# A change to a kernel

A Trainium2 kernel in Tile. Each change is traced through the code before it is run; then its result is given, and at the end why.

## The inputs

From the reference program:

~~~python
kernel_name = 'mk_cond_seq_d4_seqx_r4_2796f5'
~~~

The reference program's inputs, by name, type and shape:

~~~text
x: float32 [4, 512, 288]
cond_1152: float32 [4, 288]
L0_cond_w_adaln: float32 [288, 1728]
L0_cond_b_adaln: float32 [1728]
L0_cond_w_qkv: float32 [288, 864]
L0_cond_b_qkv: float32 [864]
L0_cond_w_proj: float32 [288, 288]
L0_cond_b_proj: float32 [288]
L0_cond_w_gate: float32 [288, 4]
L0_cond_w1: float32 [4, 288, 1152]
L0_cond_b1: float32 [4, 1152]
L0_cond_w2: float32 [4, 1152, 288]
L0_cond_b2: float32 [4, 288]
L1_cond_W_qkv: float32 [288, 864]
L1_cond_b_qkv: float32 [864]
L1_cond_W_proj: float32 [288, 288]
L1_cond_b_proj: float32 [288]
L1_cond_W_fc1: float32 [288, 1152]
L1_cond_b_fc1: float32 [1152]
L1_cond_W_fc2: float32 [1152, 288]
L1_cond_b_fc2: float32 [288]
L1_cond_W_ada: float32 [288, 1728]
L1_cond_b_ada: float32 [1728]
L2_cond_qkv_w: float32 [288, 864]
L2_cond_qkv_b: float32 [864]
L2_cond_proj_w: float32 [288, 288]
L2_cond_proj_b: float32 [288]
L2_cond_fc1_w: float32 [288, 1152]
L2_cond_fc1_b: float32 [1152]
L2_cond_fc2_w: float32 [1152, 288]
L2_cond_fc2_b: float32 [288]
L2_cond_ada_w: float32 [288, 1728]
L2_cond_ada_b: float32 [1728]
L3_cond_qkv_w: float32 [288, 864]
L3_cond_qkv_b: float32 [864]
L3_cond_out_w: float32 [288, 288]
L3_cond_out_b: float32 [288]
L3_cond_w1: float32 [288, 1152]
L3_cond_b1: float32 [1152]
L3_cond_w2: float32 [1152, 288]
L3_cond_b2: float32 [288]
L3_cond_ada_w: float32 [288, 1728]
L3_cond_ada_b: float32 [1728]
~~~

## The kernel

This version passes the check below. Parts that the changes do not touch are left out, as marked.

~~~python
from contextlib import ExitStack
import numpy as np
import concourse.bass as bass
import concourse.tile as tile
from concourse import mybir
from concourse._compat import with_exitstack
from concourse.masks import make_identity
F32 = mybir.dt.float32
AF = mybir.ActivationFunctionType
ALU = mybir.AluOpType
AX = mybir.AxisListType
B, S, C = 4, 512, 288
NH, HD = 16, 18
NE = 4
FF = 4 * C
P = 128
KP = 96
NK = C // KP
HP = 32
HG = P // HP
NG = NH // HG
NT = B * S // P
TB = S // P
NF = FF // P
NL = 4
EPS = 1e-6
ONE = HD
SCALE = HD**-0.5
OVER_HEADS = 2
KF = 2
RC = C - KF * P
NR = 3
CX = KF * P + NR * RC
HO = HD + 1
UQ = 2 * HG * HO
NQ = NG * UQ
NQB = -(-NQ // P)
LEAD = 6
N_UNITS = B * NG
N_STEPS = N_UNITS * TB
ATT_GAPS = 2 * (LEAD + N_STEPS + 1)
MLP_GAPS = 2 * NF
BT = 2 * P
N_BLOCKS = 2 * B * S // BT + NE - 1
INSIDE = (44, 56)
RATE = 1.6
SLACK = 8
EARLY = 4
TRIOS = [[0, 1, 2], [3, 4, 5], [6, 7, 8]]
DUOS = [[0, 1], [2, 3], [4, 5], [6, 7], [8]]
@with_exitstack
def tile_dit_blocks(ctx: ExitStack, tc: tile.TileContext, x_in, cond_t, sel_den, sel_b, w_gate, layers, out):
    nc = tc.nc
    const = ctx.enter_context(tc.tile_pool(name="const", bufs=1))
    wpool = ctx.enter_context(tc.tile_pool(name="wpool", bufs=1))
    work = ctx.enter_context(tc.tile_pool(name="work", bufs=2))
    small = ctx.enter_context(tc.tile_pool(name="small", bufs=2))
    psum = ctx.enter_context(tc.tile_pool(name="psum", bufs=1, space=bass.MemoryType.PSUM))
    dram = ctx.enter_context(tc.tile_pool(name="dram", bufs=2, space=bass.MemoryType.DRAM))
    ctx.enter_context(tc.manual_schedule())
    banks = psum.tile([P, 8, 512], F32, name="banks")
    n_layers = len(layers)
    flow = {"now": 0, "turn": 0, "others": (6, 7), "credit": 0.0, "rate": 0.0}
    chain, beside = [], []
    ready = {}
    products, lanes, loads, spreads, casts, moves = [], [], [], [], [], []
    open_product, open_lane, open_load, open_spread, open_cast, open_move = [], [], [], [], [], []
    WAIT = "wait"
    class Whole(float):
        pass
    BANK = "bank"
    def mark(key, delay=1):
        ready[key] = flow["now"] + delay
    def other():
        flow["turn"] += 1
        free = flow["others"]
        return banks[:, free[flow["turn"] % len(free)], :]
    def task(where, due, reads, gen):
        where.append((due, reads, gen))
        where.sort(key=lambda item: item[0])
    def take(where, late_only, slack=0):
        for i, (due, reads, gen) in enumerate(where):
            if late_only and due + slack > flow["now"]:
                return None
            if all(ready.get(key, 1 << 30) <= flow["now"] for key in reads):
                return where.pop(i)
        return None
    def fill(where, started, us, slack=0):
        while True:
            if not started:
                item = take(where, us <= 0, slack)
                if item is None:
                    return us
                started.append(item)
            if us <= 0 and started[0][0] + slack > flow["now"]:
                return us
            try:
# ... lines 98 to 104 left out
    def fill_others():
        fill(lanes, open_lane, 1.0, SLACK)
        fill(moves, open_move, 1.0, SLACK)
        fill(loads, open_load, 1000.0)
        fill(spreads, open_spread, 1000.0)
        fill(casts, open_cast, 1000.0)
    def gap(us):
        flow["now"] += 1
        before = flow["turn"]
        wanted = any(item[1] for item in chain + beside)
        fill(products, open_product, 0.0 if wanted else us)
        used = flow["turn"] != before or bool(open_product)
        fill_others()
        if chain or beside:
            close_all()
            follow(used)
    def whole_products(us):
        flow["now"] += 1
        fill_others()
        flow["now"] += 1
        done = 0.0
        while True:
            if not open_product:
                item = take(products, done > us)
                if item is None:
                    break
                open_product.append(item)
            elif done > us and open_product[0][0] > flow["now"]:
                break
            took = close()
# ... lines 135 to 139 left out
    def follow(used):
        flow["credit"] = min(flow["credit"] + flow["rate"], 3.0)
        bank = [not used]
        def piece(item):
            if item[1]:
                if not bank[0]:
                    return False
                bank[0] = item[1] = False
            cost = next(item[0], None)
            if cost is None:
                (chain if item in chain else beside).remove(item)
                return False
            if cost is BANK:
                item[1] = True
                return piece(item)
            if cost is WAIT:
                return False
            flow["credit"] -= cost
            return True
        for item in beside + chain:
            if item[1]:
                piece(item)
        for item in list(beside):
            if not item[1]:
                go_on = piece(item)
                while go_on and flow["credit"] > 0:
                    go_on = piece(item)
        for item in list(chain):
            while flow["credit"] > 0 and piece(item):
                pass
    def rebase(start):
        for key in ready:
            ready[key] += start - flow["now"]
        flow["now"] = start
    def close():
        us = 0.0
# ... lines 176 to 186 left out
    def close_all():
        while open_product:
            if next(open_product[0][2], None) is None:
                open_product.pop()
    silu_c = const.tile([P, KF + 1, B], F32, name="silu_c")
    nc.sync.dma_start(silu_c[:, :KF, :], cond_t[: KF * P, :].rearrange("(k p) b -> p k b", p=P))
    nc.sync.dma_start(silu_c[:RC, KF, :], cond_t[KF * P :, :])
    x = const.tile([P, NT, C], F32, name="x")
    wg = const.tile([P, KF + 1, NE], F32, name="wg")
    ident = const.tile([P, P], F32, name="ident")
    make_identity(nc, ident)
    ones = const.tile([P, P], F32, name="ones")
    nc.gpsimd.memset(ones, 1.0)
    minus_half = const.tile([P, TB], F32, name="minus_half")
    nc.gpsimd.memset(minus_half, -0.5)
    mxs = [const.tile([P, TB, HG], F32, name=f"mx{i}") for i in range(2)]
    spreads_of = [const.tile([P, 2, S], F32, name=f"qk{i}") for i in range(4)]
    def clear():
        for t in spreads_of:
            nc.gpsimd.memset(t, 0.0)
        mark("cleared")
        yield 0.5
# ... lines 209 to 211 left out
    def load_attention(l):
        w, t = layers[l], w_att[l]
        wqk = wpool.tile([P, NK, NQ + C], F32, tag="wqk", name=f"wqk{l}")
# ... lines 215 to 218 left out
        else:
            src = w["wqk"].rearrange("(k p) s (h d) -> p k s h d", p=KP, d=HP)
            bias = w["bqk"].rearrange("(o j d) s g -> o s g j d", o=1, d=HP)
            t["wqk"] = wqk[:, :, :NQ]
            wv = t["wv"] = wqk[:, :, NQ:]
            def load_unit(g, queue):
                for s in range(2):
                    at = slice(g * UQ + s * HG * HO, g * UQ + (s + 1) * HG * HO)
                    for k in range(NK):
                        queue.dma_start(
                            wqk[:KP, k, at].rearrange("p (j d) -> p j d", d=HO),
                            src[:, k, s, g * HG : (g + 1) * HG, :HO],
                        )
                    queue.dma_start(
                        wqk[KP : KP + 1, NK - 1, at].rearrange("p (j d) -> p j d", d=HO), bias[:, s, g, :, :HO]
                    )
                mark(("loaded", l, g), 6)
            def load_values():
                nc.sync.dma_start(wv[:KP], w["wv"].rearrange("(k p) f -> p k f", p=KP))
                nc.sync.dma_start(wv[KP : KP + 1, NK - 1, :], w["bv"])
            def load_whole(n):
                whole = work.tile([P, NK * S], F32, tag="hm", bufs=4, name="whole").rearrange(
                    "p (g k s f) -> p g k s f", g=n, k=NK, s=2
                )
                rows = w["wqk"].rearrange("(k p) s (g f) -> p k s g f", p=KP, f=P)
                for g in range(n):
                    for s in range(2):
                        nc.sync.dma_start(whole[:KP, g, :, s, :], rows[:, :, s, g, :])
                        nc.sync.dma_start(
                            whole[KP : KP + 1, g, NK - 1, s, :], w["bqk"][:, s, g : g + 1].rearrange("p o -> o p")
                        )
                return whole
            t["load unit"], t["load values"], t["load whole"] = load_unit, load_values, load_whole
            if l > 0:
                for g in range(NG):
                    load_unit(g, nc.sync)
                    if g == 0:
                        load_values()
                    if l == OVER_HEADS + 1 and g < NG - 1:
                        for _ in range(5):
                            yield WAIT
        mark(("loaded", l), 6)
        yield 0.0
    def load_projection(l):
        w, t = layers[l], w_att[l]
        wp = wpool.tile([P, NG, C], F32, tag="wp", name=f"wp{l}")
        t["wp"] = wp
        if l == OVER_HEADS:
            nc.sync.dma_start(wp[:KP, :NK, :], w["wp"].rearrange("(k p) f -> p k f", p=KP))
            nc.sync.dma_start(wp[KP : KP + 1, NK - 1, :], w["bp"])
        else:
            nc.sync.dma_start(wp, w["wp"].rearrange("(g p) f -> p g f", p=P))
        mark(("projection", l), 6)
        yield 0.0
    def scale_queries(l, g):
        at = slice(g * UQ, g * UQ + HG * HO)
        for k in range(NK):
            q = w_att[l]["wqk"][: KP + (1 if k == NK - 1 else 0), k, at]
            nc.gpsimd.tensor_scalar_mul(q, q, SCALE)
        mark(("weights", l, g), 1 if l == 0 else 5)
        yield 0.2
    w_mlp = {}
    def load_rest(src, name):
        rest = wpool.tile([P, 3, P], F32, tag="w1r", bufs=2, name=f"w1r_{name}")
        rows = src.rearrange("o r (i j c) -> j r (o i) c", i=3, j=3)
        for j in range(3):
            nc.sync.dma_start(rest[j * RC : (j + 1) * RC], rows[j])
        return rest
    def load_mlp(l, e):
        w = layers[l]
        f = 3 * P
        t = w_mlp[l, e] = {"w1": [], "w2": []}
        for i in range(NF // 3):
            full = wpool.tile([P, KF, f], F32, tag="w1", bufs=4, name=f"w1_{l}_{e}_{i}")
            cols = slice(i * f, (i + 1) * f)
            nc.sync.dma_start(full, w["w1"][e, : KF * P, cols].rearrange("(k p) f -> p k f", p=P))
            if i == 0:
                rest = load_rest(w["w1"][e : e + 1, KF * P :, :], f"{l}_{e}")
            t["w1"].append((full, rest[:, i, :]))
            w2 = wpool.tile([P, 3, C], F32, tag="w2", bufs=4, name=f"w2_{l}_{e}_{i}")
            nc.sync.dma_start(w2, w["w2"][e, cols, :].rearrange("(n p) c -> p n c", p=P))
            t["w2"].append(w2)
            if i == 1:
                t["b1"] = wpool.tile([P, NF], F32, tag="b1", bufs=2, name=f"b1_{l}_{e}")
                nc.sync.dma_start(t["b1"], w["b1"][e])
                t["b2"] = wpool.tile([P, C], F32, tag="b2", bufs=1, name=f"b2_{l}_{e}")
                nc.sync.dma_start(t["b2"], w["b2"][e : e + 1, :].to_broadcast([P, C]))
            yield 0.0
    mods, gates, gate_rows, rows_of, w_mod = {}, {}, {}, {}, {}
    def load_modulation(l, half, kinds, tag):
        w = layers[l]
        for kind in kinds:
            wa = w_mod[l, half, kind] = (wpool if tag == "w2" else work).tile(
                [P, KF + 1, C], F32, tag=tag, bufs=4, name=f"wa_{l}_{half}_{kind}"
            )
            if kind == 0:
                w_mod[l, half] = wpool.tile([P, C], F32, tag="bada", bufs=2, name=f"bada_{l}_{half}")
            at = slice((3 * half + kind) * C, (3 * half + kind + 1) * C)
            nc.sync.dma_start(wa[:, :KF, :], w["wada"][: KF * P, at].rearrange("(k p) f -> p k f", p=P))
            nc.sync.dma_start(wa[:RC, KF, :], w["wada"][KF * P :, at])
# ... lines 319 to 323 left out
    def mod_product(l, half, kinds):
        bada = w_mod[l, half]
        if kinds.start == 0:
            rows_of[l, half] = small.tile([P, CX], F32, tag="row", bufs=1, name=f"row_{l}_{half}")
        row = rows_of[l, half]
        pr = other()
        for k in range(KF + 1):
            rows = slice(0, P if k < KF else RC)
            for kind in kinds:
                nc.tensor.matmul(
# ... lines 334 to 336 left out
        for kind in kinds:
            at = slice(kind * HP, kind * HP + B)
            nc.vector.tensor_tensor(row[at, :C], pr[at, :C], bada[at, :], ALU.add)
            if kind < 2 and half == 1 and l:
                nc.gpsimd.tensor_copy(
                    row[at, C:].rearrange("p (r c) -> p r c", c=RC),
# ... lines 343 to 348 left out
    def modulation(l, half, kinds=range(3)):
# ... lines 350 to 362 left out
        row = rows_of[l, half]
        mod = mods[l, half] = wpool.tile([P, 2, KF + 1, B], F32, tag=f"mod{half}", bufs=4, name=f"mod_{l}_{half}")
# ... lines 365 to 368 left out
        for kind in range(2):
            at = slice(kind * HP, kind * HP + B)
            pt = other()
            for k, (c0, n) in enumerate(parts):
# ... lines 373 to 377 left out
    def gate_product(l, half):
        mod_product(l, half, range(2, 3))
        yield 1.5
    def to_memory(row, name):
        mem = dram.tile([row.shape[0], C], F32, tag=f"row_{name}", bufs=1, name=f"row_mem_{name}")
        nc.sync.dma_start(mem, row)
        return mem
    def gating(l, half):
        gate = gates[l, half] = wpool.tile([P, B, C], F32, tag=f"gate{half}", name=f"gate_{l}_{half}")
        nc.sync.dma_start(
            gate.rearrange("p b c -> p (b c)"),
            gate_rows[l, half].rearrange("(o b) c -> o (b c)", o=1).to_broadcast([P, B * C]),
        )
        mark(("gate", l, half), 8)
        yield 0.0
    tokens_mod = {}
    def token_modulation(b):
        tokens_mod[b] = [work.tile([P, C], F32, tag="ho", bufs=2, name=f"mod_{k}_{b}") for k in range(2)]
        for kind in range(2):
            nc.sync.dma_start(tokens_mod[b][kind], tokens_mod["rows"][kind][b : b + 1, :].to_broadcast([P, C]))
        mark(("token mod", b), 8)
        yield 0.0
    xh, ht = {}, {}
    held = []
    def norm(l, half, b):
        key = (l, half, b)
        n = f"{l}_{half}_{b}"
        mv = small.tile([P, TB, 2], F32, tag="mv", name=f"mv_{n}")
        for t in range(TB):
            st = small.tile([P, 6], F32, tag="st", bufs=4, name=f"st_{n}_{t}")
# ... lines 408 to 410 left out
        rstd = small.tile([P, TB], F32, tag="rstd", name=f"rstd_{n}")
        scalar = (l, half) in ((OVER_HEADS, 0), (OVER_HEADS, 1), (OVER_HEADS + 1, 0))
        if scalar:
            off = small.tile([P, TB], F32, tag="off", name=f"off_{n}")
# ... lines 415 to 426 left out
        xh[key] = work.tile([P, TB, CX], F32, tag="xh", bufs=1, name=f"xh_{n}")
# ... lines 428 to 457 left out
    def chunks(l, half, b):
        key = (l, half, b)
        mod = mods[l, half]
        if half == 0:
            ht[key] = work.tile([P, NK, S], F32, tag="ht", bufs=2, name=f"ht_{l}_{half}_{b}")
        else:
            ht[key] = work.tile([P, NK, S], F32, tag="hm", bufs=4, name=f"ht_{l}_{half}_{b}")
# ... lines 465 to 480 left out
    def add_gated(t0, n, pp, gate, name, bias=None):
        b = t0 // TB
        upd = work.tile([P, 2, C], F32, tag="upd", bufs=2, name=f"upd_{name}")
        if bias is not None:
            nc.vector.tensor_tensor(upd[:, :n, :], pp, bias.unsqueeze(1).to_broadcast([P, n, C]), ALU.add)
            pp = upd[:, :n, :]
        nc.vector.tensor_tensor(upd[:, :n, :], pp, gate[:, b : b + 1, :].to_broadcast([P, n, C]), ALU.mult)
        nc.gpsimd.tensor_tensor(x[:, t0 : t0 + n, :], x[:, t0 : t0 + n, :], upd[:, :n, :], ALU.add)
    def heads(va):
        return va[:, :, : NH * HO].rearrange("p t (h d) -> p t h d", d=HO)
    def attention(l, start):
        w = w_att[l]
        PACE = (0.3, 1.0)
        qk, sums, done, ex, rec = {}, {}, {}, {}, {}
        SUMS = banks[:, 5, :]
# ... lines 496 to 499 left out
        def at_step(s):
            return start + 2 * (s - first_step) + 1
        def constants():
            va = work.tile([P, TB, NH * HO + HP - HO], F32, tag="va", bufs=1, name=f"va_{l}")
            vas.append(va)
            nc.gpsimd.memset(va, 0.0)
            nc.gpsimd.memset(heads(va)[:, :, :, ONE : ONE + 1], 1.0)
            mark(("va", l))
            yield 0.5
        def count(b):
            counts[b] += 1
            if counts[b] == TB + NQB + (2 if b < len(direct) // 2 else 0):
                mark(("first products", l, b))
        def product(to, st, mv, us):
            for k in range(NK):
                rows = slice(0, KP + (1 if k == NK - 1 else 0))
                nc.tensor.matmul(to, st(rows, k), mv(rows, k), start=k == 0, stop=k == NK - 1)
                if k < NK - 1:
                    yield us
        def values(b, t):
            pv = other()[:, :C]
            h = ht[l, 0, b]
            yield from product(
                pv, lambda r, k: h[r, k, t * P : (t + 1) * P], lambda r, k: w["wv"][r, k, :], 0.48
            )
            nc.vector.tensor_copy(heads(vas[0])[:, t, :, :HD], pv.rearrange("p (h d) -> p h d", d=HD))
            mark(("values", l, b, t), 0)
            count(b)
            yield 0.48
        packed = {}
        def queries_keys(b, m):
            h = ht[l, 0, b]
            n = min(P, NQ - m * P)
            pq = other()
            yield from product(
                pq[:n, :], lambda r, k: w["wqk"][r, k, m * P : m * P + n], lambda r, k: h[r, k, :], 0.86
            )
            t = packed[b, m] = work.tile([P, S], F32, tag="qc", bufs=3, name=f"qc_{l}_{b}_{m}")
            nc.scalar.copy(t[:n, :], pq[:n, :])
            mark(("packed", l, b, m), int(l + b > 0))
            count(b)
            yield 0.86
        def straight(u):
            h, t = ht[l, 0, 0], spreads_of[u]
            qk[u] = t
            for s in range(2):
# ... lines 546 to 549 left out
                if s:
                    mark(("spread", l, u), 1)
                    if u == direct[-1]:
                        warm = small.tile([P, 1], F32, tag="warm", bufs=1, name=f"warm_{l}")
# ... lines 554 to 573 left out
        def score(to, u, c, of, j):
            r = slice(j * HP, (j + 1) * HP)
            nc.tensor.matmul(to, qk[u][r, of, c * P : (c + 1) * P], qk[u][r, 1 - of, :], start=True, stop=True)
        def maxima(step, bank, runs):
            u, c = divmod(step + LEAD, TB)
            assert ("spread", l, u) in ready
            for j in range(HG):
                score(banks[:, bank + j, :], u, c, 0, j)
            j = 0
            for n in runs:
                nc.vector.tensor_reduce(mxs[u % 2][:, c, j : j + n], banks[:, bank + j : bank + j + n, :], AX.X, ALU.max)
                j += n
            if c == TB - 1:
                mark(("maxima", l, u), 0 if step >= 0 else 3)
        def ahead(step, c):
            u = (step + LEAD) // TB
            for j in range(0, HG, 2):
                pair = [other() for _ in range(2)]
                for i in range(2):
                    score(pair[i], u, c, 0, j + i)
                for i in range(2):
                    nc.vector.tensor_reduce(mxs[u % 2][:, c, j + i : j + i + 1], pair[i], AX.X, ALU.max)
                if j == HG - 2 and c == TB - 1:
                    mark(("maxima", l, u), 4)
                yield Whole(1.3)
        def weights(step, to, runs):
# ... lines 600 to 603 left out
            for i in range(2):
                ex[step, i] = work.tile([P, 2, S], F32, tag="ex", bufs=6, name=f"ex_{l}_{step}_{i}")
# ... lines 606 to 613 left out
        def set_maxima(u):
            pm = other()
            for c in range(TB):
                nc.tensor.transpose(pm[:HG, c * P : (c + 1) * P], mxs[u % 2][:, c], ident)
            t = work.tile([P, S], F32, tag="qm", bufs=1, name=f"maxima_{l}_{u}")
            nc.scalar.copy(t[:HG, :], pm[:HG, :])
            for j in range(HG):
                nc.sync.dma_start(qk[u][j * HP + ONE : j * HP + ONE + 1, 0, :], t[j : j + 1, :])
            mark(("set", l, u), 0)
            yield 0.5
        def sum_values(step, to, first, last):
# ... lines 625 to 637 left out
            if u not in done:
                done[u] = work.tile([P, S], F32, tag="ot", bufs=7, name=f"ot_{l}_{u}")
# ... lines 640 to 644 left out
        def denominators(u):
            pd = other()
            for c in range(TB):
                nc.tensor.transpose(pd[:, c * P : (c + 1) * P], done[u][:, c * P : (c + 1) * P], ident)
            r1 = small.tile([P, TB, HG, 1], F32, tag="r1", name=f"r1_{l}_{u}")
            nc.vector.reciprocal(
                r1, pd.rearrange("p (c j d) -> p c j d", c=TB, j=HG)[:, :, :, ONE : ONE + 1]
            )
            rec[u] = work.tile([P, TB, HG, HP], F32, tag="rows", bufs=1, name=f"rec_{l}_{u}")
            nc.gpsimd.tensor_copy(rec[u], r1.to_broadcast([P, TB, HG, HP]))
            mark(("reciprocals", l, u), 2)
            yield 0.5
        def normalise(u):
            pd = other()
            for c in range(TB):
                nc.tensor.transpose(
                    pd[:, c * P : (c + 1) * P], rec[u][:, c].rearrange("p j d -> p (j d)"), ident
                )
            nc.vector.tensor_tensor(done[u], pd, done[u], ALU.mult)
            mark(("outputs", l, u))
            yield 0.5
        def project(b, t):
            pp = other()[:, :C]
            for g in range(NG):
                nc.tensor.matmul(
                    pp, done[b * NG + g][:, t * P : (t + 1) * P], w["wp"][:, g, :], start=g == 0, stop=g == NG - 1
                )
                if g < NG - 1:
                    yield 0.48
            add_gated(b * TB + t, 1, pp.unsqueeze(1), gates[l, 0], f"a_{l}_{b}_{t}")
            if t == TB - 1:
                mark(("x", l, 1, b))
            yield 0.48
# ... lines 678 to 685 left out
            def sum_pair(step, to):
                sum_values(step - 1, to, True, False)
                sum_values(step, to, False, True)
# ... lines 689 to 729 left out
        def ring_of(b, m):
            m, b = (m - 3, b) if m >= 3 else (m - 3 + NQB, b - 1)
            if b < 0:
                return None
            return b * NG + min(NG - 1, ((m + 1) * P - 1) // UQ)
# ... lines 735 to 809 left out
    def attention_over_heads(l):
        w = w_att[l]
        GH = 4
        QUERIES = [banks[:, 6, :], banks[:, 5, :]]
        qkv, sc, pv, o, scratch, rt = {}, {}, {}, {}, {}, {}
        tiles = [(b, t) for b in range(B) for t in range(TB)]
# ... lines 816 to 833 left out
        def weigh(i, g):
            hs = slice(g * GH, (g + 1) * GH)
            if g == 0:
                sc[i] = work.tile([P, NH, NH], F32, tag="hs", bufs=4, name=f"hs_{l}_{i}")
            prod = work.tile([P, GH, NH, HD], F32, tag="va", bufs=1, name=f"pq_{l}_{i}_{g}")
            nc.vector.tensor_tensor(
                prod,
                QUERIES[i % 2][:, :C].rearrange("p (h d) -> p h d", d=HD)[:, hs, :].unsqueeze(2).to_broadcast([P, GH, NH, HD]),
                qkv[i][:, 0].unsqueeze(1).to_broadcast([P, GH, NH, HD]),
                ALU.mult,
            )
            nc.vector.tensor_reduce(sc[i][:, hs, :], prod, AX.X, ALU.add)
        def shift(i):
            top = small.tile([P, NH, 1], F32, tag="ht1", name=f"ht1_{l}_{i}")
            nc.vector.tensor_reduce(top, sc[i], AX.X, ALU.max)
            nc.gpsimd.tensor_tensor(sc[i], sc[i], top.to_broadcast([P, NH, NH]), ALU.subtract)
        def weighted(i, g):
            hs = slice(g * GH, (g + 1) * GH)
            prod = work.tile([P, GH, HD, NH], F32, tag="ex", bufs=6, name=f"pv_{l}_{i}_{g}")
            engine = nc.vector if i >= len(tiles) - 2 and g % 2 else nc.gpsimd
            engine.tensor_tensor(
                prod,
                sc[i][:, hs, :].unsqueeze(2).to_broadcast([P, GH, HD, NH]),
                qkv[i][:, 1].rearrange("p h d -> p d h").unsqueeze(1).to_broadcast([P, GH, HD, NH]),
                ALU.mult,
            )
            pv[i, g] = prod
        def summed(i, g):
            hs = slice(g * GH, (g + 1) * GH)
            if g == 0:
                o[i] = work.tile([P, NH, HD], F32, tag="ho", bufs=2, name=f"ho_{l}_{i}")
            nc.vector.tensor_reduce(o[i][:, hs, :], pv.pop((i, g)), AX.X, ALU.add)
        def denominators(i):
            den = o["den", i] = small.tile([P, NH, 1], F32, tag="hd1", name=f"hd1_{l}_{i}")
            nc.vector.tensor_reduce(den, sc[i], AX.X, ALU.add)
            nc.vector.reciprocal(den, den)
        def finish(i):
            b, t = tiles[i]
            if t == 0:
                scratch[b] = dram.tile([NH, S, HD], F32, tag="scratch", name=f"scratch_{l}_{b}")
            den = o.pop(("den", i))
            engine = nc.vector if i == len(tiles) - 1 else nc.gpsimd
            engine.tensor_tensor(o[i], o[i], den.to_broadcast([P, NH, HD]), ALU.mult)
            nc.sync.dma_start(scratch[b][:, t * P : (t + 1) * P, :].rearrange("h t d -> t h d"), o[i])
        def read(b):
            rows = work.tile([P, TB, C + 1], F32, tag="rows", bufs=1, name=f"rows_{l}_{b}")
            nc.sync.dma_start(
                rows[:, :, :C],
                scratch[b].rearrange("h t d -> (h t d)").rearrange("(n p c) -> p n c", p=P, c=C),
            )
            nc.gpsimd.memset(rows[:, :, C : C + 1], 1.0)
            xh["rows", b] = rows
        def turned(b, k):
            if k == 0:
                rt[b] = work.tile([P, NK, S], F32, tag="ht", bufs=2, name=f"rt_{l}_{b}")
            n = KP + (1 if k == NK - 1 else 0)
            to = other()
            for t in range(TB):
                nc.tensor.transpose(to[:n, t * P : (t + 1) * P], xh["rows", b][:, t, k * KP : k * KP + n], ident)
            nc.scalar.copy(rt[b][:n, k, :], to[:n, :])
        def project(b, t):
            pp = other()[:, :C]
            for k in range(NK):
                n = KP + (1 if k == NK - 1 else 0)
                nc.tensor.matmul(
                    pp, rt[b][:n, k, t * P : (t + 1) * P], w["wp"][:n, k, :], start=k == 0, stop=k == NK - 1
                )
            upd = work.tile([P, 2, C], F32, tag="upd", bufs=2, name=f"upd_a_{l}_{b}_{t}")
            nc.scalar.copy(upd[:, 0, :], pp)
            nc.gpsimd.tensor_tensor(upd[:, 0, :], upd[:, 0, :], gates[l, 0][:, b, :], ALU.mult)
            nc.gpsimd.tensor_tensor(x[:, b * TB + t, :], x[:, b * TB + t, :], upd[:, 0, :], ALU.add)
        def until(*keys):
            while any(ready.get(key, 1 << 30) > flow["now"] for key in keys):
                yield WAIT
        def turn_normed(half, b):
            yield from until(("mod", l, half), ("xh", l, half, b))
            turn = chunks(l, half, b)
            for k in range(NK):
                yield BANK
                next(turn)
                yield -0.9
        def before(b):
            yield from until(("x", l, 0, b))
            if b >= 2:
                yield from until(("first products", l, b - 2))
            yield from norm(l, 0, b)
            yield from turn_normed(0, b)
# ... lines 921 to 939 left out
        def stream():
# ... lines 941 to 970 left out
            def exps():
                for j in range(at["weighed"], at["weighed"] + 2):
                    nc.scalar.activation(sc[j], sc[j], AF.Exp)
                at["weighed"] += 2
            def waiting():
                return at["weighted"] < 4 * at["weighed"]
# ... lines 977 to 979 left out
                def next_kept():
                    s = left.pop(0)
                    if s:
                        yield BANK
                    kept(i + 1, s)
                    yield -1.5
# ... lines 986 to 1015 left out
            while at["summed"] < 4 * n:
                if not waiting() and at["weighed"] < n:
                    yield WAIT
                    yield WAIT
# ... lines 1020 to 1026 left out
    SP = mybir.EngineType.SP
    ROWS = N_BLOCKS * BT
    HALF = B // 2 - 1
    DONE = [max(4 * b + 4 + NE - 1, EARLY + NE) for b in range(B)]
    lg = const.tile([P, NT, NE], F32, name="lg")
    chosen = const.tile([P, 2, NT, NE], F32, name="chosen")
    shares = const.tile([P, 2, NT], F32, name="shares")
    places = const.tile([P, 2, NT], mybir.dt.int32, name="places")
    tick = const.tile([P, 1], F32, name="tick")
    arenas, arena_at, arena_used = [], {}, [0, 0]
    lower = const.tile([P, NE, NE], F32, name="lower")
    steps_of = const.tile([P, 8], F32, name="steps_of")
    count_up = const.tile([P, N_BLOCKS], F32, name="count_up")
    firsts = const.tile([P, N_BLOCKS], F32, name="firsts")
    seen, opened, beyond, tail = (const.tile([P, NE], F32, name=n) for n in ("seen", "opened", "beyond", "tail"))
    n_open = const.tile([P, 1], F32, name="n_open")
    expert_of = const.tile([P, N_BLOCKS], F32, name="expert_of")
    early = const.tile([P, N_BLOCKS], F32, name="early")
    lists = [const.tile([1, N_BLOCKS], mybir.dt.int32, name=f"list{i}") for i in range(2)]
    x_mem = dram.tile([ROWS, C], F32, tag="x_mem", bufs=1, name="x_mem")
    y_mem = dram.tile([ROWS, C], F32, tag="y_mem", bufs=1, name="y_mem")
    scatters, stores = [], []
    blocks, thirds, hx, block_at = {}, {}, {}, {}
    def order_after(inst, others):
        for o in others:
            tc.add_manual_dep(
                inst.ins, o.ins.name,
                mybir.DependencyInfo(mybir.DependencyClass.Sync, mybir.DependencyReason.DATA),
                reason="rows of memory by index",
            )
    def unordered(inst, group, but=()):
        keep = [o.ins for o in but]
        tc.declare_no_dep(inst.ins, group=group, keep=keep, reason="distinct rows of memory")
        tc.add_to_no_dep_group(group, inst.ins)
# ... lines 1061 to 1080 left out
    def clear_memory():
        zeros = work.tile([P, NK * S], F32, tag="hm", bufs=4, name="zeros")[:, :S]
        nc.gpsimd.memset(zeros, 0.0)
        for name, mem in (("x_mem", x_mem), ("y_mem", y_mem)):
            flat = mem.rearrange("r c -> (r c)").rearrange("(p f) -> p f", p=P)
            n = ROWS * C // P
            for at in range(0, n, S):
                m = min(S, n - at)
                nc.sync.dma_start(flat[:, at : at + m], zeros[:, :m])
                yield WAIT
            mark(("cleared", name))
    def logits(b):
        key = (0, 1, b)
        h = work.tile([P, NK, S], F32, tag="hm", bufs=4, name=f"hl_{b}")
# ... lines 1095 to 1107 left out
        lt = work.tile([P, S], F32, tag="qm", bufs=1, name=f"lt_{b}")[:NE, :]
# ... lines 1109 to 1116 left out
    def tiny(shape, tag):
        n = int(np.prod(shape))
        if tag not in arena_at:
            n = max(n, NE * N_BLOCKS) if tag.startswith("taken") else n
            if arena_used[0] + n > arena_used[1]:
                arenas.append(
                    work.tile([P, NH, NH], F32, tag="hs", bufs=4, name=f"arena{len(arenas)}").rearrange("p a b -> p (a b)")
# ... lines 1124 to 1137 left out
        more, same = tiny(shape[1:], "taken"), tiny(shape[1:], "taken2")
# ... lines 1139 to 1150 left out
        both = tiny([TB, NE], "both")
# ... lines 1152 to 1159 left out
        both = blocks["both", b].rearrange("p t e -> p (t e)")
# ... lines 1161 to 1170 left out
    def place(b):
        counts = blocks.pop(("counts", b))
        ts = slice(b * TB, (b + 1) * TB)
        V = nc.vector
        def by_tile(t):
            return t.unsqueeze(1).to_broadcast([P, TB, NE])
# ... lines 1177 to 1194 left out
        at, open_at = tiny([TB, NE], "at"), tiny([TB, NE], "open_at")
# ... lines 1196 to 1201 left out
        sel, of = tiny([2, TB, NE], "sel"), tiny([2, TB], "of")
# ... lines 1203 to 1215 left out
        more = tiny([NE, N_BLOCKS], "taken2")
# ... lines 1217 to 1255 left out
        both = blocks.pop(("both", b))
# ... lines 1257 to 1275 left out
    def listing(last):
        V = nc.vector
        one = slice(0, 1)
        N = N_BLOCKS
        grid = [1, N, N]
        def row(name):
            return tiny([N], name)[one]
        def square(name):
            return work.tile([P, 2, C], F32, tag="upd", bufs=2, name=f"{name}_{last}")[one].rearrange(
                "p a c -> p (a c)"
            )[:, : N * N].rearrange("p (i j) -> p i j", i=N)
        def mine(t):
            return t.unsqueeze(2).to_broadcast(grid)
        def theirs(t):
            return t.unsqueeze(1).to_broadcast(grid)
        here, pos, sq = row("here"), row("pos"), square("sq")
        used = early[one]
        if not last:
            room = tiny([NE, N], "taken")[one]
            g4 = tiny([NE], "total")[one]
            V.tensor_scalar(here, firsts[one], float(BT), None, ALU.add)
            shape = [1, NE, N]
            V.tensor_tensor(
# ... lines 1299 to 1334 left out
    def load_block(i):
# ... lines 1336 to 1342 left out
        room = work.tile([P, NK, S], F32, tag="hm", bufs=4, name=f"block_{i}").rearrange("p k s -> p (k s)")
        xs = room[:, : 2 * CX].rearrange("p (t c) -> p t c", t=2)
        hx[i] = room[:, 2 * CX : 2 * CX + NK * BT].rearrange("p (k s) -> p k s", k=NK)
        d = nc.sync.dma_start(
            xs[:, :, :C], x_mem[bass.ds(block_at[i][0] * BT, BT), :].rearrange("(p t) c -> p t c", t=2)
        )
        order_after(d, scatters)
# ... lines 1350 to 1353 left out
    def load_third(n):
        i, j = divmod(n, 3)
        w, e = layers[0], bass.ds(block_at[i][1], 1)
        f = 3 * P
        cols = slice(j * f, (j + 1) * f)
        w1 = wpool.tile([P, KF, f], F32, tag="w1", bufs=4, name=f"w1_b{i}_{j}")
        nc.sync.dma_start(w1, w["w1"][e, : KF * P, cols].rearrange("o (k p) f -> p (o k) f", p=P))
        if j == 0:
            rest = load_rest(w["w1"][e, KF * P :, :], f"b{i}")
            b1 = wpool.tile([P, NF], F32, tag="b1", bufs=2, name=f"b1_b{i}")
            nc.sync.dma_start(b1, w["b1"][e].rearrange("o p f -> p (o f)"))
            thirds[i] = (rest, b1)
        w2 = wpool.tile([P, 3, C], F32, tag="w2", bufs=4, name=f"w2_b{i}_{j}")
        nc.sync.dma_start(w2, w["w2"][e, cols, :].rearrange("o (n p) c -> p (o n) c", p=P))
        thirds[i, j] = (w1, w2)
        mark(("third", n), 0)
        yield 0.0
    def load_b2(i):
        b2 = wpool.tile([P, C], F32, tag="b2", name=f"b2_b{i}")
        nc.sync.dma_start(b2, layers[0]["b2"][bass.ds(block_at[i][1], 1), :].to_broadcast([P, C]))
        blocks["b2", i] = b2
        yield 0.0
    def turn_block(i):
# ... lines 1377 to 1381 left out
        to = other()
        for k in range(KF):
            for t in range(2):
                nc.tensor.transpose(to[:, k * BT + t * P : k * BT + (t + 1) * P], xs[:, t, k * P : (k + 1) * P], ident)
        nc.scalar.copy(hx[i][:, :KF, :].rearrange("p k s -> p (k s)"), to)
        yield 0.6
        to = other()
        n = NR * RC
        for t in range(2):
            nc.tensor.transpose(to[:n, t * P : (t + 1) * P], xs[:, t, KF * P :], ident)
        nc.scalar.copy(hx[i][:n, KF, :], to[:n, :BT])
        mark(("turned", i))
        yield 0.3
    def expert_block(i):
        PY, UP = 0, 2
        US = 0.5
        def wait_for(key):
            while ready.get(key, 1 << 30) > flow["now"]:
                gap(US)
        def up(g, fs):
            wait_for(("third", 3 * i + g))
            rest, b1 = thirds[i][:2]
            w1 = thirds[i, g][0]
            for j in range(3):
                for k in range(KF):
                    nc.tensor.matmul(
                        banks[:, UP + j, :BT], w1[:, k, j * P : (j + 1) * P], hx[i][:, k, :], start=k == 0, stop=False
                    )
                gap(US)
            for j in range(3):
                r = slice(j * RC, (j + 1) * RC)
                nc.tensor.matmul(banks[:, UP + j, :BT], rest[r, g, :], hx[i][r, KF, :], start=False, stop=True)
            if g == 2:
                mark(("block read", i), 0)
            hid = []
            for j, f in enumerate(fs):
                t = work.tile([P, S], F32, tag="ot", bufs=7, name=f"hid_b{i}_{f}")[:, :BT]
                nc.scalar.activation(t, banks[:, UP + j, :BT], AF.Gelu_apprx_tanh, bias=b1[:, f : f + 1])
                hid.append(t)
            return hid
        def down(g, fs, hid):
            w2 = thirds[i, g][1]
            for j, f in enumerate(fs):
                for t in range(2):
                    nc.tensor.matmul(
                        banks[:, PY + t, :C], hid[j][:, t * P : (t + 1) * P], w2[:, j, :], start=f == 0, stop=f == NF - 1
                    )
                if f < NF - 1:
                    gap(US)
            mark(("third free", 3 * i + g), 0)
            if g == 2:
                y = blocks["y", i] = work.tile([P, 2, C], F32, tag="upd", bufs=2, name=f"y_b{i}")
                nc.vector.tensor_tensor(
                    y, banks[:, PY : PY + 2, :C], blocks.pop(("b2", i)).unsqueeze(1).to_broadcast([P, 2, C]), ALU.add
                )
                mark(("block out", i))
                gap(US)
        wait_for(("turned", i))
        for g, fs in enumerate(TRIOS):
            hid = up(g, fs)
            if pending_down:
                pending_down.pop()()
            pending_down.append(lambda g=g, fs=fs, hid=hid: down(g, fs, hid))
    def store_block(i):
        d = nc.sync.dma_start(
            y_mem[bass.ds(block_at[i][0] * BT, BT), :].rearrange("(p t) c -> p t c", t=2), blocks.pop(("y", i))
        )
        unordered(d, "y_mem", stores[-1:])
        stores.append(d)
        mark(("stored", i), 6)
        yield 0.0
    def gather(b):
        for h in range(2):
            room = work.tile([P, NK, S], F32, tag="hm", bufs=4, name=f"outs_{b}_{h}").rearrange("p k s -> p (k s)")
# ... lines 1456 to 1510 left out
            def load(i=i):
                yield from load_block(i)
                mark(("block", i), 0)
# ... lines 1514 to 1526 left out
    def mlp(l, e, b, groups, hook=None, home="ot"):
        h, w, gate = ht[l, 1, b], w_mlp[l, e], gates[l, 1]
        func = AF.Gelu if l == 2 else AF.Gelu_apprx_tanh
        US = 0.5
        def up(fs):
            for j, f in enumerate(fs):
                full = w["w1"][f // 3][0]
                for k in range(KF):
                    nc.tensor.matmul(
                        banks[:, 4 + j, :], full[:, k, (f % 3) * P : (f % 3 + 1) * P], h[:, k, :],
                        start=k == 0, stop=False,
                    )
                gap(US)
            hid = []
            for j, f in enumerate(fs):
                r = slice((f % 3) * RC, (f % 3 + 1) * RC)
                nc.tensor.matmul(banks[:, 4 + j, :], w["w1"][f // 3][1][r, :], h[r, KF, :], start=False, stop=True)
            if home == "hm":
                room = work.tile([P, NK, S], F32, tag="hm", bufs=4, name=f"hid_{l}_{e}_{b}_{fs[0]}")
            for j, f in enumerate(fs):
                if home == "hm":
                    t = room[:, j, :]
                else:
                    t = work.tile([P, S], F32, tag="ot", bufs=7, name=f"hid_{l}_{e}_{b}_{f}")
                nc.scalar.activation(t, banks[:, 4 + j, :], func, bias=w["b1"][:, f : f + 1])
                hid.append(t)
            return hid
        def down(fs, hid):
            for f, hf in zip(fs, hid):
                for t in range(TB):
                    nc.tensor.matmul(
                        banks[:, t, :C], hf[:, t * P : (t + 1) * P], w["w2"][f // 3][:, f % 3, :],
                        start=f == 0, stop=f == NF - 1,
                    )
                if f < NF - 1:
                    gap(US)
            if hook is not None and fs[-1] % 3 == 2:
                hook(fs[-1] // 3)
            if fs[-1] == NF - 1:
                for i in range(TB // 2):
                    t0 = b * TB + 2 * i
                    add_gated(t0, 2, banks[:, 2 * i : 2 * i + 2, :C], gate, f"m_{l}_{e}_{b}_{i}", w["b2"])
                    if l == n_layers - 1:
                        nc.sync.dma_start(
                            out[t0 * P : (t0 + 2) * P, :].rearrange("(t p) c -> p t c", p=P), x[:, t0 : t0 + 2, :]
                        )
                mark(("x", l + 1, 0, b))
                gap(US)
        for fs in groups:
            hid = up(fs)
            if pending_down:
                pending_down.pop()()
            pending_down.append(lambda fs=fs, hid=hid: down(fs, hid))
    def half_mlp(l, b, half, hook=None):
        h, w, gate = ht[l, 1, b], w_mlp[l, 0], gates[l, 1]
        func = AF.Gelu if l == 2 else AF.Gelu_apprx_tanh
        PY, UP = 0, 2
        US = 0.3
        s = slice(half * BT, (half + 1) * BT)
        def up(fs):
            for j, f in enumerate(fs):
                full = w["w1"][f // 3][0]
                for k in range(KF):
                    nc.tensor.matmul(
                        banks[:, UP + j, :BT], full[:, k, (f % 3) * P : (f % 3 + 1) * P], h[:, k, s],
                        start=k == 0, stop=False,
                    )
                gap(US)
            for j, f in enumerate(fs):
                r = slice((f % 3) * RC, (f % 3 + 1) * RC)
                nc.tensor.matmul(banks[:, UP + j, :BT], w["w1"][f // 3][1][r, :], h[r, KF, s], start=False, stop=True)
            hid = []
            for j, f in enumerate(fs):
                t = work.tile([P, S], F32, tag="ot", bufs=7, name=f"hid_{l}_{b}_{half}_{f}")[:, :BT]
                nc.scalar.activation(t, banks[:, UP + j, :BT], func, bias=w["b1"][:, f : f + 1])
                hid.append(t)
            return hid
        def down(fs, hid):
            if fs[0] == 0:
                for t in range(2):
                    r = slice(t * HP, t * HP + 1)
                    nc.tensor.matmul(banks[:, PY + t, :C], ones[r, :], w["b2"][r, :], start=True, stop=False)
            for f, hf in zip(fs, hid):
                for t in range(2):
                    nc.tensor.matmul(
                        banks[:, PY + t, :C], hf[:, t * P : (t + 1) * P], w["w2"][f // 3][:, f % 3, :],
                        start=False, stop=f == NF - 1,
                    )
                if f < NF - 1:
                    gap(US)
                if hook is not None and f % 3 == 2:
                    hook(f // 3)
            if fs[-1] == NF - 1:
                t0 = b * TB + 2 * half
                y = work.tile([P, 2, C], F32, tag="upd", bufs=2, name=f"upd_m_{l}_{b}_{half}")
                nc.scalar.copy(y, banks[:, PY : PY + 2, :C])
                nc.gpsimd.tensor_tensor(y, y, gate[:, b : b + 1, :].to_broadcast([P, 2, C]), ALU.mult)
                nc.gpsimd.tensor_tensor(x[:, t0 : t0 + 2, :], x[:, t0 : t0 + 2, :], y, ALU.add)
                if half == 1:
                    mark(("x", l + 1, 0, b), 5)
                gap(US)
        for fs in DUOS:
            hid = up(fs)
            if pending_down:
                pending_down.pop()()
# ... lines 1632 to 1639 left out
    def load_tokens(b):
        nc.sync.dma_start(
            x[:, b * TB : (b + 1) * TB, :], x_in[b * S : (b + 1) * S, :].rearrange("(t p) c -> p t c", p=P)
        )
        mark(("x", 0, 0, b), 0 if b == 0 else 6)
# ... lines 1645 to 1655 left out
    def load_later():
        load_tokens(1)
        yield WAIT
        nc.sync.dma_start(wg[:, :KF, :], w_gate[: KF * P, :].rearrange("(k p) e -> p k e", p=P))
        nc.sync.dma_start(wg[:RC, KF, :], w_gate[KF * P :, :])
        for b in range(2, B):
            for _ in range(8):
                yield WAIT
            load_tokens(b)
    task(loads, -100, [("spread", 0, 2)], load_later())
    steps = {}
    for l in range(n_layers):
# ... lines 1668 to 1684 left out
        before = [("x", l - 1, 1, B - 1)] if l else []
        task(casts, base + 20, [("gate row", l, 0)] + before + ([("step", 0, 6)] if l == 0 else []), gating(l, 0))
        before = [("x", l, 0, B - 1)] if l else []
# ... lines 1688 to 1708 left out
        task(loads, base, [("mlp", l - 1)], load_mlp(l, 0))
    flow["now"] = -1
    list(clear())
    while ready.get(("ht", 0, 0, 0), 1 << 30) > flow["now"]:
        gap(0.5)
    rebase(starts["attention", 0] - 12)
    for _ in range(12):
        gap(1.0)
    def lead_attention(l, **more):
        rebase(starts["attention", l])
        steps[l](**more)
        assert flow["now"] == starts["mlp", l]
        flow["others"] = (7,)
    def flush(l):
        while pending_down:
            pending_down.pop()()
        close_all()
        mark(("mlp", l), 0)
    def loader(l, e):
        tiles = load_mlp(l, e)
        next(tiles)
        return lambda i: next(tiles, None)
    lead_attention(0)
    flow["others"] = (5, 6, 7)
    for i in range(N_BLOCKS):
        expert_block(i)
    flush(0)
    def early_mlp(b):
        assert ready[("ht", 1, 1, b)] <= flow["now"]
        mlp(1, 0, b, TRIOS, home="hm")
        while pending_down:
            pending_down.pop()()
        mark(("early MLP", b), 0)
    def begin_chain():
        flow["others"] = (2, 7)
        flow["rate"] = 1.0
        chain.append([attention_over_heads(OVER_HEADS), False])
    lead_attention(1, inside={step: lambda b=b: early_mlp(b) for b, step in enumerate(INSIDE)}, tail=begin_chain)
    flow["rate"] = RATE
    flow["others"] = (4, 7)
    for b in range(len(INSIDE), B):
        while ready.get(("ht", 1, 1, b), 1 << 30) > flow["now"]:
            gap(0.5)
        for half in range(2):
            half_mlp(1, b, half, hook=loader(2, 0) if (b, half) == (B - 1, 1) else None)
    flush(1)
    for b in range(B):
        while any(ready.get(key, 1 << 30) > flow["now"] for key in (("ht", 2, 1, b), ("gate", 2, 1))):
            gap(0.5)
        rebase(starts["mlp", 2] + 2 * b * MLP_GAPS)
        for half in range(2):
            half_mlp(2, b, half)
    flush(2)
    assert not chain and not beside
    lead_attention(3)
    for b in range(B):
        mlp(3, 0, b, TRIOS)
    flush(3)
    assert not products and not lanes and not loads and not spreads
_NAMES = [
    dict(qkv="L0_cond_{}_qkv", proj="L0_cond_{}_proj", ada="L0_cond_{}_adaln", fc1="L0_cond_{}1", fc2="L0_cond_{}2"),
# ... lines 1770 to 1773 left out
def _lay_out(inputs):
    def get(l, part, which):
        pattern = _NAMES[l][part]
        if "{W}" in pattern:
            return np.asarray(inputs[pattern.replace("{W}", "W" if which == "w" else "b")])
        return np.asarray(inputs[pattern.format(which)])
# ... lines 1780 to 1792 left out
    for l in range(NL):
        w, bias = get(l, "qkv", "w"), get(l, "qkv", "b")
        e = NE if l == 0 else 1
        arrays.update({
# ... lines 1797 to 1803 left out
        if l == OVER_HEADS:
            arrays.update({
                f"{l}_wqkv": w,
                f"{l}_bqkv": bias.reshape(1, 3 * C),
                f"{l}_wp": get(l, "proj", "w"),
                f"{l}_bp": get(l, "proj", "b").reshape(1, C),
# ... lines 1810 to 1813 left out
        bqk = np.zeros((2, NH, HP), np.float32)
        bqk[..., :HD] = bias[: 2 * C].reshape(2, NH, HD)
        bqk[1, :, ONE] = -1.0
        wp = np.zeros((NH, HP, C), np.float32)
        wp[:, :HD, :] = get(l, "proj", "w").reshape(NH, HD, C)
        wp[0, ONE, :] = get(l, "proj", "b")
        arrays.update({
            f"{l}_wqk": wqk.reshape(C, 2, NH * HP),
            f"{l}_bqk": bqk.reshape(2, NG, P).transpose(2, 0, 1),
            f"{l}_wv": w[:, 2 * C :],
            f"{l}_bv": bias[2 * C :].reshape(1, C),
            f"{l}_wp": wp.reshape(NH * HP, C),
        })
    return {k: np.ascontiguousarray(v) for k, v in arrays.items()}
def _build(tc, nc, ins, out, n_layers=NL):
    layers = [
        {k.removeprefix(f"{l}_"): ap for k, ap in ins.items() if k.startswith(f"{l}_")} for l in range(n_layers)
    ]
    tile_dit_blocks(
        tc, ins["x"], ins["cond_t"], ins["sel_den"], ins["sel_b"], ins["w_gate"], layers, out
    )
def kernel(**inputs):
    import concourse.bacc as bacc
    from concourse.bass_utils import run_bass_kernel_spmd
    nc = bacc.Bacc("TRN2", target_bir_lowering=False, num_devices=1)
    laid = _lay_out(inputs)
    ins = {
        k: nc.dram_tensor(f"in_{k}", v.shape, mybir.dt.from_np(v.dtype), kind="ExternalInput").ap()
        for k, v in laid.items()
    }
    out = nc.dram_tensor("out_x", (B * S, C), F32, kind="ExternalOutput").ap()
# ... lines 1845 to 1849 left out
~~~

## The check

Each version is built for the chip and then run in the instruction-level simulator with its race detector on. The run must end, and the outputs must be finite and agree with the reference within bounds. A version can fail by a data race, a semaphore race, a deadlock, NaN or inf, wrong values, a read of memory that it has not written, or a refusal by the build. The simulator fills memory that was never written with NaN and refuses most reads of bytes that still belong to an earlier tile. Tile gives a tile its slot at its first write; tiles of one tag take their slots in the order in which the code first writes them, while other ready work may be reordered; a deadlock over slots is found when the kernel is built.

## Change 1, to the kernel above

~~~diff
--- before.py
+++ after.py
@@ -60,7 +60,7 @@
     ctx.enter_context(tc.manual_schedule())
     banks = psum.tile([P, 8, 512], F32, name="banks")
     n_layers = len(layers)
-    flow = {"now": 0, "turn": 0, "others": (6, 7), "credit": 0.0, "rate": 0.0}
+    flow = {"now": 0, "turn": 0, "others": (6, 7), "credit": 0.0, "rate": 0.0, "up": 0}
     chain, beside = [], []
     ready = {}
     products, lanes, loads, spreads, casts, moves = [], [], [], [], [], []
@@ -1584,21 +1584,25 @@
         US = 0.3
         s = slice(half * BT, (half + 1) * BT)
         def up(fs):
+            flow["up"] = 1 - flow["up"]
+            half_of = slice(flow["up"] * BT, (flow["up"] + 1) * BT)
             for j, f in enumerate(fs):
                 full = w["w1"][f // 3][0]
                 for k in range(KF):
                     nc.tensor.matmul(
-                        banks[:, UP + j, :BT], full[:, k, (f % 3) * P : (f % 3 + 1) * P], h[:, k, s],
+                        banks[:, UP + j, half_of], full[:, k, (f % 3) * P : (f % 3 + 1) * P], h[:, k, s],
                         start=k == 0, stop=False,
                     )
                 gap(US)
             for j, f in enumerate(fs):
                 r = slice((f % 3) * RC, (f % 3 + 1) * RC)
-                nc.tensor.matmul(banks[:, UP + j, :BT], w["w1"][f // 3][1][r, :], h[r, KF, s], start=False, stop=True)
+                nc.tensor.matmul(
+                    banks[:, UP + j, half_of], w["w1"][f // 3][1][r, :], h[r, KF, s], start=False, stop=True
+                )
             hid = []
             for j, f in enumerate(fs):
                 t = work.tile([P, S], F32, tag="ot", bufs=7, name=f"hid_{l}_{b}_{half}_{f}")[:, :BT]
-                nc.scalar.activation(t, banks[:, UP + j, :BT], func, bias=w["b1"][:, f : f + 1])
+                nc.scalar.activation(t, banks[:, UP + j, half_of], func, bias=w["b1"][:, f : f + 1])
                 hid.append(t)
             return hid
         def down(fs, hid):
~~~

### Trace

1. The hunks, in order.
 - `flow` gains the key `"up": 0`. It is a host-side integer used while the program is built; no memory is touched.
 - `half_mlp.up` flips `flow["up"]` on entry and forms `half_of`, which is columns 0:256 or 256:512.
 - The KF products write `banks[:, UP + j, half_of]` instead of `:BT` (banks 2 and 3).
 - The rest product writes the same slice.
 - The activation reads the same slice. The hidden tile (tag "ot", `[:, :BT]`) does not change.

2. Does the new key collide with anything? The printed users of `flow` read "now", "turn", "others", "credit" and "rate" by name, and `rebase` iterates over `ready`, not `flow`. Inside `half_mlp`, `up` is a function and `"up"` a string key. `half_of` is new and distinct from the argument `half`. Nothing clashes.

3. Loops by hand. `DUOS` has 5 groups, so one call toggles five times.
 - First call (b=2, half=0): the toggles give 1, 0, 1, 0, 1, so columns 256:512, 0:256, 256:512, 0:256, 256:512.
 - Second call: 0, 1, 0, 1, 0.
 - Last group `[8]` has only j=0, so only bank 2.
 - `half_of` is computed once on entry and held in a local, so all three users in one call agree, even across `gap`.
 - Shapes: the output is [128, 256] fp32, the moving operand `h[:, k, s]` is 256 wide, and the activation maps [128, 256] to [128, 256]. The offset is 256·4 = 1024 bytes and the end 2048, so the output stays inside one bank and is 4-byte aligned.

4. Does `start` in one half destroy a sum in the other? The Trainium skill on PSUM says that a first matmul clears the written bits of the whole 2 KiB bank over the quadrants written, but not the data. A loss needs an unfinished group in the other half. In group n, bank 2 receives k=0 (`start=k == 0`), k=1, then the rest product with `stop=True`, all before `up(fs)` returns. Group n+1 opens in the other half only after that, because the calls follow one another in `for fs in DUOS`. The earlier half holds finished data, which the clear leaves alone, and no later matmul adds to it before its own `start=True`. The sums hold.

5. Can a `gap` inside `up` write banks 2 or 3?
 - Between k=1 and the rest product, `gap(US)` runs products and the chain. `flow["others"] = (4, 7)` precedes the first `half_mlp`, and `QUERIES` names banks 6 and 5.
 - Work begun under `(2, 7)` could still be open in bank 2. With a chain present, `gap` calls `close_all()`, which finishes an open product, and the printed chain users of `other()`, such as `project` and `turned`, emit write and read together.
 - `early_mlp` uses banks 0–6 but runs within `lead_attention(1, ...)`, and drains `pending_down` itself.
 - `kept`, parts of `stream` and `chunks` are left out. The printed lines show no right-half user of banks 2 or 3.

6. Is there now an unordered PE write beside an ACT read? Group n's activation reads bank 2 columns 256:512 while group n+1 writes columns 0:256. The bytes are disjoint, but the Trainium skill states that two engines on one bank and quadrant collide even at disjoint columns. Previously the overlap of bytes gave the dependency. Now the order has to come from the bank. `banks` is a single PSUM tensor, `psum.tile([P, 8, 512], ...)`, and Tile's dependency tracking serializes any same-bank pair of two engines within a tensor, whatever the columns. The matmul of group n+1 therefore still waits for the activation. The intended overlap is not gained, and the collision is avoided. `manual_schedule` fixes order; no printed line disables dependencies for `banks`, since `declare_no_dep` is called in `unordered` for memory rows.

7. Two PE writes from different row tiles into one bank? The rest product uses rows `(f % 3) * RC`: for [0, 1], rows 0 and 32 go to banks 2 and 3; for [2, 3], rows 64 and 0. In one group each goes to its own bank. The next write into bank 2 is a 128-row product of the next group, behind the activation wait of step 6. No pair of narrow tiles shares a bank newly.

8. Reads before writes, and slots. The activation reads exactly the 256 columns that the three products just wrote. Tag "ot" keeps 7 buffers with the same number and order of first writes; `down` reads `hid` unchanged from banks 0 and 1. No wait cycle arises, as the emission order is the old one.

9. Weighing. The riskiest access is the activation on one half beside the next group's matmul on the other half of the same bank. It closes on `banks` being one tensor tracked by bank. Written bits close on `stop=True` preceding the next `start`. What remains is the left-out chain code and the exactness of bank tracking. The forecast is a pass.

Verdict before the run: it passes the check (chance of passing: 89 in 100).

### Result

The version passed the check.

## Why change 1 passed

A near version failed with a data race:

~~~text
PsumBankConflict: PSUM bank conflict (core 0): PE WRITE(banks_74) and the earlier PE WRITE(banks_74) both use PSUM bank 3, partitions 0-31, and nothing orders them: the earlier instruction is PE instruction #3728 and engine PE is only synchronized with PE instructions through #3716. PSUM collision: two Tensor Engine matmuls from different row tiles (stationary operands at SBUF partitions 0 and 32, tiling mode 32x128) write the same PSUM bank quadrant (partitions 0-127 and 0-127) without ordering. The PE array runs different row tiles of one tiling mode concurrently; on trn2 this is NRT error 1004 (PSUM_COLLISION) at 4 or more fp32 columns per matmul and silently wrong sums at 1-2 columns.
[cut]
~~~

From that version to this one:

~~~diff
--- before.py
+++ after.py
@@ -1586,11 +1586,11 @@
         def up(fs):
             flow["up"] = 1 - flow["up"]
-            to = banks[:, UP + flow["up"], :]
+            half_of = slice(flow["up"] * BT, (flow["up"] + 1) * BT)
             for j, f in enumerate(fs):
                 full = w["w1"][f // 3][0]
                 for k in range(KF):
                     nc.tensor.matmul(
-                        to[:, j * BT : (j + 1) * BT], full[:, k, (f % 3) * P : (f % 3 + 1) * P], h[:, k, s],
-                        start=k == 0 and j == 0, stop=False,
+                        banks[:, UP + j, half_of], full[:, k, (f % 3) * P : (f % 3 + 1) * P], h[:, k, s],
+                        start=k == 0, stop=False,
                     )
                 gap(US)
@@ -1598,10 +1598,10 @@
                 r = slice((f % 3) * RC, (f % 3 + 1) * RC)
                 nc.tensor.matmul(
-                    to[:, j * BT : (j + 1) * BT], w["w1"][f // 3][1][r, :], h[r, KF, s], start=False, stop=True
+                    banks[:, UP + j, half_of], w["w1"][f // 3][1][r, :], h[r, KF, s], start=False, stop=True
                 )
             hid = []
             for j, f in enumerate(fs):
                 t = work.tile([P, S], F32, tag="ot", bufs=7, name=f"hid_{l}_{b}_{half}_{f}")[:, :BT]
-                nc.scalar.activation(t, to[:, j * BT : (j + 1) * BT], func, bias=w["b1"][:, f : f + 1])
+                nc.scalar.activation(t, banks[:, UP + j, half_of], func, bias=w["b1"][:, f : f + 1])
                 hid.append(t)
             return hid
~~~

The change could most easily have broken on the rest products of one DUOS group. Their stationary rows start at `(f % 3) * RC`, which is 0 and 32 for `[0, 1]`, so they are different row tiles. This version writes them to `banks[:, UP + j, half_of]`, and `j` puts them in banks 2 and 3. The near version put both in `to = banks[:, UP + flow["up"], :]`, side by side in one bank. Its message names bank 3 and stationary partitions 0 and 32 in mode 32x128; the pair is likely the rest products of `[0, 1]` or `[6, 7]`.

The deciding rule is in the message and the Trainium skill's PSUM page: different row tiles of one tiling mode must not write one bank quadrant unordered, even at disjoint columns. Queue order on PE does not count.

The new half columns hold for two further reasons. Each group is closed by `stop=True` before the next opens in the other half, so the bank-wide clear touches only finished sums. The activation and the next group's products share the tensor `banks`, whose same-bank accesses by two engines are serialized. The chip itself is not run.

The trace in hindsight. The forecast was right. Step 7 decided it: it sent rows 0 and 32 to banks 2 and 3, exactly the separation that the near version lacked. Steps 4 and 6 closed the bank-wide clear and the matmul beside the activation.

Step 8 is false in "`down` reads `hid` unchanged from banks 0 and 1": `hid` holds SBUF tiles of tag "ot", and banks 0 and 1 are what `down` writes (`banks[:, PY + t, :C]`, PY = 0). The conclusion does not depend on it.

Step 5 rested partly on left-out lines of `stream`, `kept` and `chunks`. The pass settles, for the simulator, that doubt and the bank tracking in step 6. Its sentence "The printed lines show no right-half user of banks 2 or 3" holds only for work run in these gaps: `mlp` writes `banks[:, t, :C]`, 288 columns, in banks 2 and 3, but its calls are drained before the first `half_mlp` or come after the last.

To carry over. When matmul outputs are repacked within PSUM, list the start partitions of the stationary operands that meet in each bank. Matmuls of different row tiles of one tiling mode need separate banks or quadrants, or an explicit ordering, even at disjoint columns.
